# A change to a kernel

A Trainium2 kernel in raw Bass. Each change is traced through the code before it is run; then its result is given, and at the end why.

## The inputs

From the reference program:

~~~python
kernel_name = 'mk_decoder_preln_d2_seqx_r8_95ce6c'
~~~

The reference program's inputs, by name, type and shape:

~~~text
x: float32 [64, 128, 128]
ctx_512: float32 [64, 77, 64]
L0_attn_Wqkv: float32 [128, 384]
L0_attn_bqkv: float32 [384]
L0_attn_Wout: float32 [128, 128]
L0_attn_bout: float32 [128]
L0_attn_omega: float32 [2, 16, 8, 32]
L0_attn_quad_nodes: float32 [2]
L0_attn_quad_weights: float32 [2]
L0_xattn_Wq: float32 [128, 1024]
L0_xattn_Wk: float32 [64, 1024]
L0_xattn_Wv: float32 [64, 1024]
L0_xattn_Wo: float32 [1024, 128]
L0_xattn_bo: float32 [128]
L0_ffn_wqkv: float32 [2, 128, 1536]
L0_ffn_q_scale: float32 [2, 64]
L0_ffn_k_scale: float32 [2, 64]
L0_ffn_wo: float32 [2, 512, 128]
L0_ffn_ln_g: float32 [2, 128]
L0_ffn_ln_b: float32 [2, 128]
L0_ffn_w1: float32 [2, 128, 682]
L0_ffn_b1: float32 [2, 682]
L0_ffn_w2: float32 [2, 341, 128]
L0_ffn_b2: float32 [2, 128]
L1_attn_norm_weight: float32 [128]
L1_attn_fwd_W_in: float32 [772, 128]
L1_attn_fwd_conv_w: float32 [512, 4]
L1_attn_fwd_conv_b: float32 [512]
L1_attn_fwd_dt_bias: float32 [4]
L1_attn_fwd_A_log: float32 [4]
L1_attn_fwd_D: float32 [4]
L1_attn_fwd_norm_w: float32 [256]
L1_attn_fwd_W_out: float32 [128, 256]
L1_attn_bwd_W_in: float32 [772, 128]
L1_attn_bwd_conv_w: float32 [512, 4]
L1_attn_bwd_conv_b: float32 [512]
L1_attn_bwd_dt_bias: float32 [4]
L1_attn_bwd_A_log: float32 [4]
L1_attn_bwd_D: float32 [4]
L1_attn_bwd_norm_w: float32 [256]
L1_attn_bwd_W_out: float32 [128, 256]
L1_attn_proj_W: float32 [128, 256]
L1_attn_proj_b: float32 [128]
L1_xattn_Wq: float32 [128, 128]
L1_xattn_bq: float32 [128]
L1_xattn_Wk: float32 [64, 128]
L1_xattn_bk: float32 [128]
L1_xattn_Wv: float32 [64, 128]
L1_xattn_bv: float32 [128]
L1_xattn_Wo: float32 [128, 128]
L1_xattn_bo: float32 [128]
L1_ffn_W1: float32 [16, 128, 64]
L1_ffn_b1: float32 [16, 64]
L1_ffn_W2: float32 [16, 64, 128]
L1_ffn_b2: float32 [16, 128]
L1_ffn_Wr: float32 [128, 16]
L1_ffn_br: float32 [16]
~~~

## The kernel

This version passes the check below. Parts that the changes do not touch are left out, as marked.

~~~python
from contextlib import ExitStack
import numpy as np
import concourse.bass as bass
from concourse import mybir
F32 = mybir.dt.float32
ALU = mybir.AluOpType
ACT = mybir.ActivationFunctionType
AX = mybir.AxisListType.X
T = 128
C = 128
LN_EPS = 1e-5
class Steps:
# ... lines 13 to 20 left out
        for sem in self.sems:
            eng.sem_inc(sem, self.per_trip)
    def did(self, name, lane):
        n = lane % len(self.sems)
        order = self.orders[n]
        assert order[self.next[n]] == (name, lane), (order[self.next[n]], name, lane)
        self.next[n] = (self.next[n] + 1) % self.per_trip
        return self.sems[n], 1
    def at(self, name, trip, lane, ago=0):
        n = lane % len(self.sems)
        place = self.orders[n].index((name, lane)) + 1
        return self.sems[n], trip * self.per_trip + (self.per_trip * (1 - ago) + place)
class Batch:
    def __init__(self, base, trip=None, turn=2):
        self.base, self.trip, self.turn, self.lane, self.slot = base, trip, turn, base % 2, base % 4
# ... lines 36 to 44 left out
class Stage:
    def __init__(self, sem, names):
        self.sem, self.names, self.next = sem, names.split(), 0
    def start(self, eng):
        eng.sem_inc(self.sem, 2 * len(self.names))
    def did(self, name):
        assert self.names[self.next] == name, (self.names[self.next], name)
        self.next = (self.next + 1) % len(self.names)
        return self.sem, 1
    def at(self, name, b, ago=0):
        per = len(self.names)
        return self.sem, b.times(per, (2 - ago) * per + self.names.index(name) + 1)
def pipeline(eng, count, depth, step, turn=2):
    first = -(-depth // turn) * turn
    first += (count - first) % turn
    for n in range(first):
        step(lambda lag: Batch(n - lag) if n >= lag else None)
    with eng.Fori(0, (count - first) // turn) as trip:
        for n in range(first, first + turn):
# ... lines 64 to 78 left out
    def sem(self, name):
        self.sems.append(self.nc.alloc_semaphore(f"{self.prefix}_{name}"))
        return self.sems[-1]
# ... lines 82 to 95 left out
    g.after = m.sb("after", [128, 128])
# ... lines 97 to 126 left out
def both(m, name, shape):
    return [m.sb(f"{name}{lane}", shape) for lane in (0, 1)]
# ... lines 129 to 133 left out
def rsqrt_of_variance(sc, act, trip, l, rstd, mv, eps, ln="lnv", exp="rstd"):
# ... lines 135 to 137 left out
def linear_attention(nc, g):
# ... lines 139 to 141 left out
    with ExitStack() as stack:
# ... lines 143 to 152 left out
        stats, mv, rstd = both(m, "stats", [T, 6]), both(m, "mv", [T, 2]), both(m, "rstd", [T, 2])
# ... lines 154 to 186 left out
        pool_norm = Stage(m.sem("pool_norm"), "xb")
# ... lines 188 to 192 left out
        with nc.Block() as block:
            @block.sync
            def _(sp):
# ... lines 196 to 210 left out
                def step(at):
                    b = at(NORM)
                    if b:
                        src = flat(g.x[:, bass.ds(b.index if b.trip is None else sp.snap(b.index), 1), :])
                        sp.wait_ge(*pool_norm.at("xb", b, ago=2))
# ... lines 216 to 218 left out
            def _(gp):
# ... lines 220 to 227 left out
                pool_norm.start(gp)
# ... lines 229 to 232 left out
                def step(at):
                    b = at(NORM)
                    if b:
                        gp.wait_ge(*vec_norm.at("xn", b))
                        gp.tensor_tensor(flat(g.x[:, bass.ds(b.index, 1), :]), xin[b.lane][:], bout[:], ALU.add
                                         ).then_inc(*pool_norm.did("xb"))
# ... lines 239 to 248 left out
            def _(sc):
# ... lines 250 to 254 left out
                for stage in (act_norm, act_qkv, act_feat, act_out, act_last):
                    stage.start(sc)
# ... lines 257 to 306 left out
            def _(te):
                for stage in (pe_norm, pe_qkv, pe_feat, pe_score, pe_out, pe_last):
                    stage.start(te)
# ... lines 310 to 394 left out
            def _(v):
# ... lines 396 to 402 left out
                v.scalar_tensor_tensor(out=fbias[:, 0:1], in0=fbias[:, 1:2], scalar=0.5, in1=node[:], op0=ALU.mult,
                                       op1=ALU.subtract).then_inc(prep, 1)
# ... lines 405 to 407 left out
                scale = freq[:].unsqueeze(2).to_broadcast([C, R, M])
# ... lines 409 to 412 left out
                for stage in (vec_norm, vec_qkv, vec_feat, vec_mask, vec_out):
                    stage.start(v)
                v.wait_ge(prep, 8)
                def mask(b, u):
                    v.wait_ge(*pe_score.at(f"s{u}", b))
                    v.tensor_tensor(sm[b.lane][:, u].rearrange("p a i h t -> p (a i h) t"),
                                    score[:].rearrange("p a i t -> p (a i) t"),
                                    g.tri[:].unsqueeze(1).to_broadcast([T, 8, T]), ALU.mult
# ... lines 421 to 425 left out
                def step(at):
                    b = at(LAST)
                    if b:
# ... lines 429 to 435 left out
                        v.tensor_tensor(att[l][:].rearrange("p (h e) -> p h e", e=HD), pvT[:, :, 0:HD],
                                        rden[l][:, 1].unsqueeze(2).to_broadcast([T, H, HD]), ALU.mult
# ... lines 438 to 469 left out
                    if b:
                        l = b.lane
                        v.wait_ge(*act_norm.at("rstd", b))
                        v.tensor_scalar(xn[l][:], xin[l][:], mv[l][:, 0:1], rstd[l][:, 1:2], ALU.subtract, ALU.mult
                                        ).then_inc(*vec_norm.did("xn"))
                    b = at(QKV)
                    if b:
# ... lines 477 to 479 left out
                        v.tensor_tensor(qk, qk, ss[l][:, 2].unsqueeze(2).to_broadcast([T, 2 * H, HD]), ALU.mult
# ... lines 481 to 485 left out
                    if b:
                        one = flat(g.x[:, bass.ds(b.index, 1), :])
                        v.wait_ge(*pe_last.at("y", b))
                        v.tensor_tensor(one, one, feat[:, 1, 0:C], ALU.add).then_inc(*vec_out.did("x"))
# ... lines 490 to 493 left out
def cross_attention(nc, g):
    H, HD, CD, S = 16, 64, g.d["ctx_512"].shape[2], g.d["ctx_512"].shape[1]
# ... lines 496 to 498 left out
    with ExitStack() as stack:
# ... lines 500 to 572 left out
        stats, mv, rstd = both(m, "stats", [T, 6]), both(m, "mv", [T, 2]), both(m, "rstd", [T, 2])
# ... lines 574 to 601 left out
        pool_norm = Stage(m.sem("pool_norm"), "xb")
        pool_prob = Stage(m.sem("pool_prob"), "norm")
        NORM, TURN, KEY, SOFT, SUMS, PROB, OUT = range(7)
        NZERO = 1
        one = lambda b: flat(g.x[:, bass.ds(b.index, 1), :])
# ... lines 607 to 611 left out
        with nc.Block() as block:
# ... lines 613 to 632 left out
            def _(gp):
                gp.memset(eps[:], LN_EPS).then_inc(zeroed, 1)
                pool_norm.start(gp)
                pool_prob.start(gp)
                gp.wait_ge(loaded, 16)
                def step(at):
                    b = at(SUMS)
                    if b:
                        gp.wait_ge(*vec_sum.at("rsum", b))
                        gp.tensor_tensor(prob[b.slot][:], prob[b.slot][:],
                                         sm[b.lane][:, 1].unsqueeze(2).to_broadcast([T, H, S]), ALU.mult
                                         ).then_inc(*pool_prob.did("norm"))
                    b = at(NORM)
                    if b:
                        gp.wait_ge(*vec_norm.at("xn", b))
                        gp.tensor_tensor(one(b), one(b), bo[:], ALU.add).then_inc(*pool_norm.did("xb"))
                pipeline(gp, g.NB, OUT + 1, step, turn=4)
            @block.scalar
            def _(sc):
                sc.preload_act_table_set("natural_log_exp_and_others")
                for stage in (act_norm, act_turn, act_key, act_soft, act_prob, act_out):
                    stage.start(sc)
# ... lines 655 to 695 left out
            def _(te):
                for stage in (pe_turn, pe_key, pe_prob, pe_out):
                    stage.start(te)
# ... lines 699 to 704 left out
                def step(at):
# ... lines 706 to 718 left out
                    if b:
                        te.wait_ge(*pool_prob.at("norm", b))
# ... lines 721 to 769 left out
            def _(v):
                for stage in (vec_norm, vec_soft, vec_sum, vec_out):
                    stage.start(v)
                v.wait_ge(zeroed, NZERO)
                def step(at):
                    b = at(SOFT)
                    if b:
                        l = b.lane
                        two = lambda ap: ap[:, 0:2 * HB].rearrange("p (a h) -> p a h", a=2)
                        v.wait_ge(*pe_key.at("s", b))
                        v.tensor_reduce(two(mx[l]), wide_ps, AX, ALU.max).then_inc(*vec_soft.did("max0"))
                        v.tensor_reduce(mx[l][:, 2 * HB:H], tail_ps, AX, ALU.max).then_inc(*vec_soft.did("max1"))
                        v.wait_ge(*vec_soft.at("max0", b))
                        v.tensor_tensor(wide(prob[b.slot]), wide_ps,
                                        two(mx[l]).unsqueeze(3).to_broadcast([T, 2, HB, S]), ALU.subtract
                                        ).then_inc(*vec_soft.did("sub0"))
                        v.wait_ge(*vec_soft.at("max1", b))
                        v.tensor_tensor(tail(prob[b.slot]), tail_ps,
                                        mx[l][:, 2 * HB:H].unsqueeze(2).to_broadcast([T, H - 2 * HB, S]), ALU.subtract
                                        ).then_inc(*vec_soft.did("sub1"))
                    b = at(SUMS)
                    if b:
                        l = b.lane
                        v.wait_ge(*act_soft.at("exp", b))
                        v.wait_ge(*pool_prob.at("norm", b, ago=2))
                        v.tensor_reduce(sm[l][:, 0], prob[b.slot][:], AX, ALU.add).then_inc(*vec_sum.did("sum"))
                        v.wait_ge(*vec_sum.at("sum", b))
                        v.reciprocal(sm[l][:, 1], sm[l][:, 0]).then_inc(*vec_sum.did("rsum"))
                    b = at(NORM)
                    if b:
                        l = b.lane
                        v.bn_stats(stats[l][:], one(b)).then_inc(*vec_norm.did("stats"))
                        v.wait_ge(*vec_norm.at("stats", b))
                        v.memset(rstd[l][:, 1:2], 0.0)
                        v.bn_aggr(mv[l][:], stats[l][:]).then_inc(*vec_norm.did("mv"))
                    b = at(OUT)
                    if b:
                        v.wait_ge(*pe_out.at("y", b))
                        v.wait_ge(*pool_norm.at("xb", b))
                        v.tensor_tensor(one(b), one(b), y_ps[:, 0:C], ALU.add).then_inc(*vec_out.did("x"))
                    b = at(NORM)
                    if b:
                        l = b.lane
                        v.wait_ge(*act_norm.at("rstd", b))
                        v.wait_ge(*pe_turn.at("xnT", b, ago=2))
                        v.tensor_scalar(xn[l][:], one(b), mv[l][:, 0:1], rstd[l][:, 1:2], ALU.subtract, ALU.mult
                                        ).then_inc(*vec_norm.did("xn"))
                pipeline(v, g.NB, OUT + 1, step, turn=4)
QK_SCALE = 8.0
ROT_DIM = 64
def shape_tables():
    window, half = 64, np.arange(0, ROT_DIM, 2, dtype=np.float32)
    t = np.arange(T, dtype=np.float32)
    freqs = t[:, None] * (np.float32(1.0) / np.float32(10000.0) ** (half / ROT_DIM))[None, :]
    base = (half + 0.4 * ROT_DIM) / (1.4 * ROT_DIM)
    scale = base[None, :] ** ((t - T // 2) / float(window // 2))[:, None]
    rot = np.zeros((T, 2, 2, ROT_DIM), np.float32)
    for side, s in enumerate((scale * QK_SCALE, 1.0 / scale)):
        rot[:, side, 0] = np.concatenate([np.cos(freqs) * s] * 2, axis=-1)
        rot[:, side, 1] = np.concatenate([-np.sin(freqs) * s, np.sin(freqs) * s], axis=-1)
    return {"rot": rot}
def laid_out(inputs):
    return {"ctx_T": np.ascontiguousarray(np.swapaxes(np.asarray(inputs["ctx_512"]), 1, 2))}
def local_attention(nc, g, layer):
    H, HD = 8, ROT_DIM
    PAIRS, INNER, HALF = H // 2, H * HD, C // 2
    d = g.d
    first = layer == 0
    with ExitStack() as stack:
        m = Memory(nc, stack, f"l{layer}")
        wqkv = m.sb("wqkv", [C, 3, INNER])
        wo = m.sb("wo", [2 * HD, PAIRS, C])
        rot = m.sb("rot", [T, 2, 2, HD])
        qks = m.sb("qks", [T, 2, 2, HD])
# ... lines 844 to 849 stand in the diff
        sq, rc, rs = (both(m, n, [T, 2, H, HD]) for n in ("sq", "rc", "rs"))
        ss = both(m, "ss", [T, 3, 2 * H])
        val = [m.sb(f"val{i}", [T, H, HD]) for i in range(4)]
        qT, kT = both(m, "qT", [2 * HD, PAIRS, T]), both(m, "kT", [2 * HD, PAIRS, T])
        prob = [m.sb(f"prob{i}", [T, 2, PAIRS, T]) for i in range(4)]
        probT = both(m, "probT", [T, 2, PAIRS, T])
        mx, sm = both(m, "mx", [T, 2, PAIRS]), both(m, "sm", [T, 2, H])
        attT = both(m, "attT", [2 * HD, PAIRS, T])
        qk_ps = m.ps("qk_ps", [128, 2, 512])
        v_ps, att_ps = m.ps("v_ps", [128, 512]), m.ps("att_ps", [128, PAIRS, T])
        turn_ps = m.ps("turn_ps", [128, 2, PAIRS, T])
# ... lines 861 to 872 stand in the diff
        act_rot = Stage(m.sem("act_rot"), "sq ssm lnn rn")
        act_turn = Stage(m.sem("act_turn"), "qT kT")
        act_exp = Stage(m.sem("act_exp"), "exp")
        act_att = Stage(m.sem("act_att"), "pT0 pT1 oT")
        act_ln = Stage(m.sem("act_ln"), "lnv rstd")
        pe_hT = Stage(m.sem("pe_hT"), "hT")
        pe_qk = Stage(m.sem("pe_qk"), "qk")
        pe_score = Stage(m.sem("pe_score"), "qT kT v s")
        pe_att = Stage(m.sem("pe_att"), "pT0 pT1 pv ao")
# ... lines 882 to 887 stand in the diff
        wide = lambda ap: ap.rearrange("p a j t -> p (a j t)")
        with nc.Block() as block:
            @block.sync
            def _(sp):
                sp.dma_start(wqkv[:], d["L0_ffn_wqkv"][layer].rearrange("c (a n) -> c a n", a=3)).then_inc(loaded, 16)
                sp.dma_start(wo[:], d["L0_ffn_wo"][layer].rearrange("(j p) n -> p j n", p=128)).then_inc(loaded, 16)
                for side, name in enumerate(("L0_ffn_q_scale", "L0_ffn_k_scale")):
                    row = d[name][layer]
                    sp.dma_start(qks[:, side, 0], row_bc(row)).then_inc(loaded, 16)
                    sp.dma_start(qks[:, side, 1, 0:HD // 2], row_bc(row[HD // 2:HD])).then_inc(loaded, 16)
                    sp.dma_start(qks[:, side, 1, HD // 2:HD], row_bc(row[0:HD // 2])).then_inc(loaded, 16)
                sp.dma_start(rot[:], d["rot"]).then_inc(loaded, 16)
                sp.wait_ge(zeroed, NZERO)
                def shifted(b, buf, done):
                    index = b.index if b.trip is None else sp.snap(b.index)
                    low = flat(g.y[:, bass.ds(index, 1), 0:HALF])
                    high = flat(g.y[0:T - 1, bass.ds(index, 1), HALF:C])
                    def issue():
                        sp.dma_start(buf[b.lane][:, 0:HALF], low).then_inc(done[b.lane], 16)
                        sp.dma_start(buf[b.lane][1:T, HALF:C], high).then_inc(done[b.lane], 16)
                    return issue
                def step(at):
                    b = at(OUT)
                    if b:
                        issue = shifted(b, h2, h2_in)
                        sp.wait_ge(*vec_y.at("y", b))
                        issue()
                    b = at(READY)
# ... lines 916 to 922 stand in the diff
                pipeline(sp, g.NB, LN + 1, step, turn=4)
            @block.gpsimd
            def _(gp):
                gp.memset(eps[:], LN_EPS).then_inc(zeroed, 1)
                gp.memset(lnscale[:], 10.0 * float(np.log(2.0))).then_inc(zeroed, 1)
                for l in (0, 1):
                    gp.memset(h[l][:], 0.0).then_inc(zeroed, 1)
# ... lines 930 to 936 stand in the diff
                    if b:
                        l = b.lane
                        gp.wait_ge(*pool_sum.at("rot", b))
                        gp.wait_ge(*act_rot.at("rn", b))
# ... lines 941 to 952 stand in the diff
                        gp.wait_ge(*vec_rot.at("sin1", b))
                        gp.tensor_tensor(wide(rc[l][:]), wide(rc[l][:]), wide(rs[l][:]), ALU.add
                                         ).then_inc(*pool_sum.did("rot"))
                pipeline(gp, g.NB, LN + 1, step, turn=4)
            @block.scalar
            def _(sc):
                sc.preload_act_table_set("natural_log_exp_and_others")
                for stage in (act_in, act_hT, act_v, act_rot, act_turn, act_exp, act_att, act_ln):
                    stage.start(sc)
                sc.wait_ge(zeroed, NZERO)
                def step(at):
                    b = at(ATT)
                    if b:
                        sc.wait_ge(*pe_att.at("pv", b, ago=2))
                        for a in (0, 1):
                            sc.wait_ge(*pe_att.at(f"pT{a}", b))
                            sc.activation(probT[b.lane][:, a].rearrange("p j t -> p (j t)"),
                                          turn_ps[:, a].rearrange("p j t -> p (j t)"), ACT.Copy).then_inc(*act_att.did(f"pT{a}"))
                    b = at(LN)
                    if b:
                        l = b.lane
                        sc.wait_ge(*vec_ln.at("mv", b))
                        sc.activation(rstd[l][:, 0:1], mv[l][:, 1:2], ACT.Ln, bias=eps[:]).then_inc(*act_ln.did("lnv"))
                        sc.wait_ge(*act_ln.at("lnv", b))
                        sc.activation(rstd[l][:, 1:2], rstd[l][:, 0:1], ACT.Exp, scale=-0.5).then_inc(*act_ln.did("rstd"))
                    b = at(READY) if first else None
                    if b:
                        l = b.lane
                        sc.wait_ge(*vec_in.at("mv0", b))
                        sc.activation(rstd0[l][:, 0:1], mv0[l][:, 1:2], ACT.Ln, bias=eps[:]).then_inc(*act_in.did("lnv0"))
                        sc.wait_ge(*act_in.at("lnv0", b))
                        sc.activation(rstd0[l][:, 1:2], rstd0[l][:, 0:1], ACT.Exp, scale=-0.5).then_inc(*act_in.did("rstd0"))
                    b = at(QKV)
                    if b:
                        sc.wait_ge(*pe_qk.at("qk", b))
                        sc.wait_ge(*vec_rot.at("ss", b, ago=2))
                        sc.activation(wide(sq[b.lane][:]), qk_ps[:].rearrange("p a n -> p (a n)"), ACT.Square
                                      ).then_inc(*act_rot.did("sq"))
                    b = at(ATT)
                    if b:
                        sc.wait_ge(*pe_att.at("pv", b))
                        sc.activation(attT[b.lane][:].rearrange("p j t -> p (j t)"), att_ps[:].rearrange("p j t -> p (j t)"),
                                      ACT.Copy).then_inc(*act_att.did("oT"))
                    b = at(SCORE)
                    if b:
                        for a, (name, buf) in enumerate((("qT", qT), ("kT", kT))):
                            sc.wait_ge(*pe_score.at(name, b))
                            sc.activation(buf[b.lane][:].rearrange("p j t -> p (j t)"),
                                          turn_ps[:, a].rearrange("p j t -> p (j t)"), ACT.Copy).then_inc(*act_turn.did(name))
                        sc.wait_ge(*pe_score.at("v", b))
                        sc.activation(val[b.slot][:].rearrange("p h e -> p (h e)"), v_ps[:], ACT.Copy).then_inc(*act_v.did("v"))
                    b = at(QKV)
                    if b:
                        l = b.lane
                        sc.wait_ge(*vec_rot.at("ss", b))
                        sc.activation(ss[l][:, 0], ss[l][:, 0], ACT.Relu, bias=under[:]).then_inc(*act_rot.did("ssm"))
                        sc.wait_ge(*act_rot.at("ssm", b))
                        sc.activation(ss[l][:, 1], ss[l][:, 0], ACT.Ln, scale=2.0 ** 20, bias=floor[:]
                                      ).then_inc(*act_rot.did("lnn"))
                        sc.wait_ge(*act_rot.at("lnn", b))
                        sc.activation(ss[l][:, 2], ss[l][:, 1], ACT.Exp, scale=-0.5, bias=lnscale[:]
                                      ).then_inc(*act_rot.did("rn"))
                    b = at(TURN)
                    if b:
                        sc.wait_ge(*pe_hT.at("hT", b))
                        sc.activation(hT[b.slot][:], att_ps[:, 0], ACT.Copy).then_inc(*act_hT.did("hT"))
                    b = at(SOFT)
# ... lines 1020 to 1026 left out
                pipeline(sc, g.NB, LN + 1, step, turn=4)
            @block.tensor
            def _(te):
                for stage in (pe_hT, pe_qk, pe_score, pe_att):
                    stage.start(te)
                te.wait_ge(loaded, NLOAD)
                te.wait_ge(zeroed, NZERO)
                def step(at):
                    b = at(ATT)
                    if b:
                        te.wait_ge(*pool_prob.at("norm", b))
# ... lines 1038 to 1042 left out
                    if b:
                        te.wait_ge(*act_hT.at("hT", b))
                        te.wait_ge(*vec_rot.at("sin1", b, ago=1))
                        for a in (0, 1):
                            mm = te.matmul(qk_ps[:, a], hT[b.slot][:], wqkv[:, a], start=True, stop=True)
                        mm.then_inc(*pe_qk.did("qk"))
                    b = at(ATT)
                    if b:
                        l = b.lane
                        te.wait_ge(*act_att.at("pT1", b))
                        for j in range(PAIRS):
                            for a in (0, 1):
                                mm = te.matmul(att_ps[HD * a:HD * a + HD, j], val[b.slot][:, 2 * j + a], probT[l][:, a, j],
                                               start=True, stop=True)
                        mm.then_inc(*pe_att.did("pv"))
                    b = at(SCORE)
                    if b:
                        l = b.lane
                        te.wait_ge(*pool_norm.at("norm", b))
                        for a, name in enumerate(("qT", "kT")):
                            for j in range(PAIRS):
                                mm = te.transpose(turn_ps[:, a, j], rc[l][:, a, 2 * j:2 * j + 2].rearrange("p h e -> p (h e)"),
                                                  g.ident[:])
                            mm.then_inc(*pe_score.did(name))
                        if at(OUT):
                            te.wait_ge(*vec_y.at("y", at(OUT)))
                        te.matmul(v_ps[:], hT[b.slot][:], wqkv[:, 2], start=True, stop=True).then_inc(*pe_score.did("v"))
                    b = at(TURN)
                    if b:
                        te.wait_ge(h_in[b.lane], b.loaded(32))
                        if at(ATT):
                            te.wait_ge(*act_att.at("oT", at(ATT)))
                        te.transpose(att_ps[:, 0], h[b.lane][:], g.ident[:]).then_inc(*pe_hT.did("hT"))
                    b = at(SCORE)
                    if b:
                        l = b.lane
                        te.wait_ge(*act_turn.at("kT", b))
                        te.wait_ge(*vec_max.at("mask", b, ago=1))
                        for j in range(PAIRS):
                            for a in (0, 1):
                                rows = slice(HD * a, HD * a + HD)
                                mm = te.matmul(score_ps[:, a, j], qT[l][rows, j], kT[l][rows, j], start=True, stop=True)
                        mm.then_inc(*pe_score.did("s"))
                    b = at(ATT)
                    if b:
                        te.wait_ge(*act_att.at("oT", b))
                        if at(SCORE):
                            te.wait_ge(*act_v.at("v", at(SCORE)))
                        elif at(OUT):
                            te.wait_ge(*vec_y.at("y", at(OUT)))
                        for j in range(PAIRS):
                            mm = te.matmul(v_ps[:, 0:C], attT[b.lane][:, j], wo[:, j], start=(j == 0), stop=(j == PAIRS - 1))
                        mm.then_inc(*pe_att.did("ao"))
                pipeline(te, g.NB, LN + 1, step, turn=4)
            @block.vector
            def _(v):
                v.wait_ge(loaded, NLOAD)
                v.tensor_tensor(rot[:], rot[:], qks[:], ALU.mult).then_inc(prep, 1)
                for stage in (vec_in, vec_rot, vec_max, vec_sum, vec_y, vec_ln):
                    stage.start(v)
                v.wait_ge(prep, 1)
                def step(at):
                    b = at(SOFT)
                    if b:
                        v.wait_ge(*pe_score.at("s", b))
                        v.tensor_tensor(prob[b.slot][:].rearrange("p a j t -> p (a j) t"),
                                        score_ps[:].rearrange("p a j t -> p (a j) t"),
                                        g.local[:].unsqueeze(1).to_broadcast([T, H, T]), ALU.add
                                        ).then_inc(*vec_max.did("mask"))
# ... lines 1112 to 1117 stand in the diff
                        l = b.lane
                        v.wait_ge(*vec_max.at("mask", b))
                        v.tensor_reduce(mx[l][:], prob[b.slot][:], AX, ALU.max, negate=True
                                        ).then_inc(*vec_max.did("max"))
                    b = at(SUMS)
                    if b:
                        l = b.lane
                        v.wait_ge(*act_exp.at("exp", b))
                        v.wait_ge(*pool_prob.at("norm", b, ago=2))
                        v.tensor_reduce(sm[l][:, 0], prob[b.slot][:].rearrange("p a j t -> p (a j) t"), AX, ALU.add
                                        ).then_inc(*vec_sum.did("sum"))
                        v.wait_ge(*vec_sum.at("sum", b))
                        v.reciprocal(sm[l][:, 1], sm[l][:, 0]).then_inc(*vec_sum.did("rsum"))
                    b = at(QKV)
                    if b:
                        l = b.lane
                        tab = lambda trig, part: rot[:, :, trig, part].unsqueeze(2).to_broadcast([T, 2, H, part.stop - part.start])
                        lo, hi, whole = slice(0, HD // 2), slice(HD // 2, HD), slice(0, HD)
                        qk = qk_ps[:].rearrange("p a (h e) -> p a h e", e=HD)
                        v.wait_ge(*act_rot.at("sq", b))
                        v.wait_ge(*act_rot.at("rn", b, ago=2))
                        v.tensor_reduce(ss[l][:, 0], sq[l][:].rearrange("p a h e -> p (a h) e"), AX, ALU.add
                                        ).then_inc(*vec_rot.did("ss"))
                        v.wait_ge(*pe_score.at("kT", b, ago=2))
# ... lines 1142 to 1160 stand in the diff
                        v.bn_stats(stats0[l][:], one(g.x, b)).then_inc(*vec_in.did("st0"))
                        v.wait_ge(*vec_in.at("st0", b))
                        v.memset(rstd0[l][:, 1:2], 0.0)
                        v.bn_aggr(mv0[l][:], stats0[l][:]).then_inc(*vec_in.did("mv0"))
                    b = at(OUT)
                    if b:
                        l = b.lane
                        v.wait_ge(h2_in[l], b.loaded(32))
                        v.bn_stats(stats[l][:], h2[l][:]).then_inc(*vec_ln.did("st"))
                        v.wait_ge(*vec_ln.at("st", b))
                        v.memset(rstd[l][:, 1:2], 0.0)
                        v.bn_aggr(mv[l][:], stats[l][:]).then_inc(*vec_ln.did("mv"))
                pipeline(v, g.NB, LN + 1, step, turn=4)
def gated_mlp(nc, g, layer):
    HID = g.d["L0_ffn_w2"].shape[1]
    CH = -(-HID // 128)
    M = [min(128, HID - 128 * c) for c in range(CH)]
    N = 2 * T
    TRIPS = g.NB // 4
    d = g.d
    last = layer == 1
    with ExitStack() as stack:
        m = Memory(nc, stack, f"m{layer}")
        w1 = m.sb("w1", [C, 2, HID])
        b1 = m.sb("b1", [128, 2, CH])
        w2 = m.sb("w2", [128, CH, C])
        b2 = m.sb("b2", [T, C])
        lng, lnb = m.sb("lng", [C, 1]), m.sb("lnb", [C, 1])
        hin, ysum = (both(m, n, [T, 2, C]) for n in ("hin", "ysum"))
        hT = both(m, "hT", [C, N])
        gl, u = both(m, "gl", [128, CH, N]), both(m, "u", [128, CH, N])
        ps = [m.ps(f"ps{l}", [128, 4, 512]) for l in (0, 1)]
        loaded, zeroed = m.sem("loaded"), m.sem("zeroed")
        h_in = [m.sem(f"h_in{l}") for l in (0, 1)]
        vec = Steps([m.sem("vec_done")], ["hT", " ".join(f"u{c}" for c in range(CH)), "yb yx y" if last else "yb y"])
        act = Steps([m.sem("act_done")], [" ".join(f"g{c}" for c in range(CH))])
        pe = Steps([m.sem("pe_done")], ["hT", "ag", "o"])
        NZERO, NLOAD = 5, 16 * (6 + 2 * CH)
        with nc.Block() as block:
            @block.sync
            def _(sp):
                sp.wait_ge(zeroed, NZERO)
                sp.dma_start(w1[:], d["L0_ffn_w1"][layer].rearrange("c (a n) -> c a n", a=2)).then_inc(loaded, 16)
                sp.dma_start(b2[:], row_bc(d["L0_ffn_b2"][layer])).then_inc(loaded, 16)
                sp.dma_start(lng[:], d["L0_ffn_ln_g"][layer].unsqueeze(1)).then_inc(loaded, 16)
                sp.dma_start(lnb[:], d["L0_ffn_ln_b"][layer].unsqueeze(1)).then_inc(loaded, 16)
                whole = (CH - 1) * 128
                sp.dma_start(w2[:, 0:CH - 1], d["L0_ffn_w2"][layer, 0:whole].rearrange("(c p) n -> p c n", p=128)
                             ).then_inc(loaded, 16)
                sp.dma_start(w2[0:M[-1], CH - 1], d["L0_ffn_w2"][layer, whole:HID]).then_inc(loaded, 16)
                for c in range(CH):
                    for a in (0, 1):
                        row = d["L0_ffn_b1"][layer, HID * a + 128 * c:HID * a + 128 * c + M[c]]
                        sp.dma_start(b1[0:M[c], a, c:c + 1], row.unsqueeze(1)).then_inc(loaded, 16)
                with sp.Fori(0, TRIPS) as trip:
                    for l in (0, 1):
                        b = sp.snap(trip * 4 + 2 * l)
                        src = g.hn[:, bass.ds(b, 2), :]
                        sp.wait_ge(*pe.at("hT", trip, l, ago=1))
                        sp.dma_start(hin[l][:], src).then_inc(h_in[l], 16)
            @block.gpsimd
            def _(gp):
                gp.memset(w2[:], 0.0).then_inc(zeroed, 1)
                for l in (0, 1):
                    gp.memset(u[l][:, CH - 1], 0.0).then_inc(zeroed, 1)
                    gp.memset(gl[l][:, CH - 1], 0.0).then_inc(zeroed, 1)
            @block.scalar
            def _(sc):
                act.start(sc)
                sc.wait_ge(zeroed, NZERO)
                sc.wait_ge(loaded, NLOAD)
# ... lines 1232 to 1238 left out
            def _(te):
# ... lines 1240 to 1242 left out
                with te.Fori(0, TRIPS) as trip:
                    for l in (0, 1):
# ... lines 1245 to 1248 left out
                        mm.then_inc(*pe.did("hT", l))
                    for l in (0, 1):
                        te.wait_ge(*vec.at("hT", trip, l))
                        for c in range(CH):
                            for a in (0, 1):
                                mm = te.matmul(ps[l][0:M[c], c, N * a:N * a + N], w1[:, a, 128 * c:128 * c + M[c]],
                                               hT[l][:], start=True, stop=True)
# ... lines 1256 to 1264 left out
            def _(v):
# ... lines 1266 to 1268 left out
                with v.Fori(0, TRIPS) as trip:
                    for l in (0, 1):
                        v.wait_ge(*pe.at("hT", trip, l))
                        v.tensor_scalar(hT[l][:], ps[l][:, 3, 0:N], lng[:, 0:1], lnb[:, 0:1], ALU.mult, ALU.add
                                        ).then_inc(*vec.did("hT", l))
# ... lines 1274 to 1279 left out
                    for l in (0, 1):
                        v.wait_ge(*pe.at("o", trip, l))
                        two = lambda ap: ap[:, bass.ds(trip * 4 + 2 * l, 2), :]
                        v.tensor_tensor(ysum[l][:], ps[l][:, 3, N:2 * N].rearrange("p (i c) -> p i c", c=C),
                                        b2[:].unsqueeze(1).to_broadcast([T, 2, C]), ALU.add).then_inc(*vec.did("yb", l))
# ... lines 1285 to 1290 left out
def local_transformer(nc, g):
    with ExitStack() as stack:
        m = Memory(nc, stack, "lt")
        g.y, g.hn = m.sb("y", [T, g.NB, C]), m.sb("hn", [T, g.NB, C])
# ... lines 1295 to 1297 left out
def mamba(nc, g):
# ... lines 1299 to 1306 left out
    with ExitStack() as stack:
# ... lines 1308 to 1423 left out
        stats, mv, rstd = both(m, "stats", [T, 6]), both(m, "mv", [T, 2]), both(m, "rstd", [T, 2])
# ... lines 1425 to 1457 left out
        pool_norm = Stage(m.sem("pool_norm"), "xp xr")
# ... lines 1459 to 1461 left out
        one = lambda b: flat(g.x[:, bass.ds(b.index, 1), :])
        two = lambda ap: ap.rearrange("p a c -> p (a c)")
        by_dir = lambda ap: ap.rearrange("p (k h) t -> p k h t", k=DIRS)
        per_step = lambda ap: ap.rearrange("p (k h) -> p k h", k=DIRS).unsqueeze(3).to_broadcast([T, DIRS, NH, T])
        per_head = lambda ap: ap.unsqueeze(2).to_broadcast([T, DIRS, NH, T])
        with nc.Block() as block:
            @block.gpsimd
            def _(gp):
                for l in (0, 1):
                    gp.memset(xT[l][:], 0.0).then_inc(zeroed, 1)
                for stage in (pool_norm, pool_dt, pool_seg):
                    stage.start(gp)
                def step(at):
                    b = at(SEG)
                    if b:
# ... lines 1477 to 1480 left out
                        gp.tensor_tensor(heads(xdt[b.lane][:]), heads(xs[b.lane][:]),
                                         dt[b.lane][:].unsqueeze(2).to_broadcast([T, HEADS, HD]), ALU.mult
                                         ).then_inc(*pool_seg.did("xdt"))
                    b = at(NORM)
                    if b:
                        gp.wait_ge(*vec_norm.at("xn", b))
                        gp.tensor_tensor(r[b.lane][:], r[b.lane][:], projb[:], ALU.add).then_inc(*pool_norm.did("xp"))
                        gp.wait_ge(*pool_norm.at("xp", b))
                        gp.tensor_tensor(one(b), one(b), r[b.lane][:], ALU.add).then_inc(*pool_norm.did("xr"))
# ... lines 1490 to 1497 left out
            def _(sc):
                for stage in (act_norm, act_turn, act_dt, act_proj, act_seg, act_out):
                    stage.start(sc)
# ... lines 1501 to 1561 left out
            def _(te):
                for stage in (pe_turn, pe_proj, pe_seg, pe_out):
                    stage.start(te)
# ... lines 1565 to 1651 left out
            def _(v):
                for stage in (vec_norm, vec_dt, vec_x, vec_seg, vec_out):
                    stage.start(v)
# ... lines 1655 to 1682 left out
                def step(at):
# ... lines 1684 to 1691 left out
                    if b:
                        l = b.lane
                        v.bn_stats(stats[l][:], one(b)).then_inc(*vec_norm.did("stats"))
# ... lines 1695 to 1721 left out
                    if b:
                        l = b.lane
                        v.wait_ge(*pool_norm.at("xr", b, ago=2))
                        v.tensor_scalar(r[l][:], one(b), mv[l][:, 0:1], rstd[l][:, 1:2], ALU.subtract, ALU.mult
# ... lines 1726 to 1738 left out
                    if b:
                        l = b.lane
                        v.wait_ge(*act_out.at("rs", b))
                        v.wait_ge(*pool_norm.at("xr", b))
                        v.scalar_tensor_tensor(out=acc[l][:], in0=out_ps[:, 0:C], scalar=scale[l][:, 1, 0:1], in1=one(b),
                                               op0=ALU.mult, op1=ALU.add).then_inc(*vec_out.did("acc"))
                        v.wait_ge(*vec_out.at("acc", b))
                        v.scalar_tensor_tensor(out=one(b), in0=out_ps[:, C:2 * C], scalar=scale[l][:, 1, 1:2], in1=acc[l][:],
# ... lines 1747 to 1754 left out
def context_attention(nc, g):
    H, HD, CD, S = 16, 8, g.d["ctx_512"].shape[2], g.d["ctx_512"].shape[1]
# ... lines 1757 to 1759 left out
    with ExitStack() as stack:
# ... lines 1761 to 1766 left out
        stats, mv, rstd = both(m, "stats", [T, 6]), both(m, "mv", [T, 2]), both(m, "rstd", [T, 2])
# ... lines 1768 to 1795 left out
        pool_norm = Stage(m.sem("pool_norm"), "xb")
# ... lines 1797 to 1799 left out
        one = lambda b: flat(g.x[:, bass.ds(b.index, 1), :])
        with nc.Block() as block:
# ... lines 1802 to 1817 left out
            def _(gp):
# ... lines 1819 to 1830 left out
                pool_norm.start(gp)
# ... lines 1832 to 1834 left out
                def step(at):
                    b = at(KEY)
                    if b:
# ... lines 1838 to 1840 left out
                        gp.tensor_tensor(kblock[l][:], kT[l][:].unsqueeze(1).to_broadcast([C, 4, S]),
                                         gmask[:].unsqueeze(2).to_broadcast([C, 4, S]), ALU.mult).then_inc(*pool_key.did("kb"))
                    b = at(NORM)
                    if b:
                        gp.wait_ge(*vec_norm.at("xn", b))
                        gp.tensor_tensor(one(b), one(b), bo[:], ALU.add).then_inc(*pool_norm.did("xb"))
                pipeline(gp, g.NB, OUT + 2, step, turn=4)
            @block.scalar
            def _(sc):
                sc.preload_act_table_set("natural_log_exp_and_others")
                for stage in (act_norm, act_turn, act_key, act_soft, act_prob, act_out):
                    stage.start(sc)
# ... lines 1853 to 1898 left out
            def _(te):
                for stage in (pe_turn, pe_key, pe_prob, pe_out):
                    stage.start(te)
# ... lines 1902 to 1978 left out
            def _(v):
                for stage in (vec_norm, vec_key, vec_soft, vec_out):
                    stage.start(v)
# ... lines 1982 to 1985 left out
                def step(at):
# ... lines 1987 to 1994 left out
                    if b:
# ... lines 1996 to 1998 left out
                        v.wait_ge(*pool_norm.at("xb", b))
                        v.tensor_tensor(one(b), one(b), qkv_ps[:, 0:C], ALU.add).then_inc(*vec_out.did("x"))
                    b = at(SOFT)
                    if b:
# ... lines 2003 to 2005 left out
                        v.tensor_tensor(prob[l][:].rearrange("p (a h) s -> p a h s", a=4), scores,
                                        four(mx[l][:]).unsqueeze(3).to_broadcast([T, 4, 4, S]), ALU.subtract
                                        ).then_inc(*vec_soft.did("sub"))
                    b = at(NORM)
                    if b:
                        l = b.lane
                        v.bn_stats(stats[l][:], one(b)).then_inc(*vec_norm.did("stats"))
# ... lines 2013 to 2022 left out
                    if b:
# ... lines 2024 to 2028 left out
                        v.tensor_tensor(att[l][:].rearrange("p (h e) -> p h e", e=HD), pvT[:, :, 0:HD],
                                        rden[l][:].unsqueeze(2).to_broadcast([T, H, HD]), ALU.mult
                                        ).then_inc(*vec_out.did("att"))
                    b = at(NORM)
                    if b:
# ... lines 2034 to 2036 left out
                        v.tensor_scalar(xn[l][:], one(b), mv[l][:, 0:1], rstd[l][:, 1:2], ALU.subtract, ALU.mult
# ... lines 2038 to 2043 left out
def experts(nc, g):
    E, HID, K = 16, 64, 2
    N = E * HID
# ... lines 2047 to 2049 left out
    with ExitStack() as stack:
# ... lines 2051 to 2058 left out
        stats, mv, rstd = both(m, "stats", [T, 6]), both(m, "mv", [T, 2]), both(m, "rstd", [T, 2])
# ... lines 2060 to 2082 left out
        pool_norm = Stage(m.sem("pool_norm"), "xr")
# ... lines 2084 to 2086 left out
        one = lambda b: flat(g.x[:, bass.ds(b.index, 1), :])
        with nc.Block() as block:
# ... lines 2089 to 2097 left out
            def _(gp):
# ... lines 2099 to 2102 left out
                pool_norm.start(gp)
                pool_hid.start(gp)
                def step(at):
                    b = at(ROUTE)
                    if b:
                        l = b.lane
                        gp.wait_ge(*vec_hid.at("hb", b))
                        gp.tensor_tensor(hid[l][:], hid[l][:], gate[l][:].unsqueeze(2).to_broadcast([T, E, HID]), ALU.mult
                                         ).then_inc(*pool_hid.did("hid"))
                    b = at(NORM)
                    if b:
                        gp.wait_ge(*vec_norm.at("xn", b))
                        gp.tensor_tensor(one(b), one(b), xn[b.lane][:], ALU.add).then_inc(*pool_norm.did("xr"))
                pipeline(gp, g.NB, LAST + 1, step)
            @block.scalar
            def _(sc):
                sc.preload_act_table_set("natural_log_exp_and_others")
                for stage in (act_norm, act_turn, act_out):
                    stage.start(sc)
                sc.wait_ge(zeroed, NZERO)
                def step(at):
# ... lines 2124 to 2131 left out
                    if b:
# ... lines 2133 to 2135 left out
                        for u in (0, 1):
                            sc.wait_ge(*pe_out.at(f"hT{u}", b))
                            sc.activation(hidT[l][:, 4 * u:4 * u + 4].rearrange("p j t -> p (j t)"),
                                          turn_ps[:, 4 * u:4 * u + 4].rearrange("p j t -> p (j t)"), ACT.Relu
                                          ).then_inc(*act_out.did(f"hT{u}"))
# ... lines 2141 to 2146 left out
            def _(te):
                for stage in (pe_turn, pe_route, pe_out):
                    stage.start(te)
                te.wait_ge(loaded, NLOAD)
                def step(at):
# ... lines 2152 to 2174 left out
                    if b:
                        l = b.lane
                        te.wait_ge(*pool_hid.at("hid", b))
                        for u in (0, 1):
# ... lines 2179 to 2181 left out
                            mm.then_inc(*pe_out.did(f"hT{u}"))
# ... lines 2183 to 2185 left out
                        for j in range(CH):
                            if j % 4 == 0:
                                te.wait_ge(*act_out.at(f"hT{j // 4}", b))
# ... lines 2189 to 2192 left out
            def _(v):
                for stage in (vec_norm, vec_route, vec_hid, vec_out):
                    stage.start(v)
                v.wait_ge(loaded, NLOAD)
                v.wait_ge(zeroed, NZERO)
                def step(at):
                    b = at(NORM)
                    if b:
                        l = b.lane
                        v.bn_stats(stats[l][:], one(b)).then_inc(*vec_norm.did("stats"))
# ... lines 2203 to 2206 left out
                    if b:
                        v.wait_ge(*pe_out.at("y", b))
                        v.wait_ge(*pool_norm.at("xr", b))
                        v.tensor_tensor(one(b), one(b), y_ps[:, 0:C], ALU.add).then_inc(*vec_out.did("x"))
# ... lines 2211 to 2224 left out
                    if b:
# ... lines 2226 to 2228 left out
                        v.wait_ge(*pool_norm.at("xr", b, ago=2))
                        v.tensor_scalar(xn[l][:], one(b), mv[l][:, 0:1], rstd[l][:, 1:2], ALU.subtract, ALU.mult
                                        ).then_inc(*vec_norm.did("xn"))
                    b = at(ROUTE)
                    if b:
# ... lines 2234 to 2241 left out
                        v.tensor_tensor(gate[l][:], gate[l][:], logit[l][:, 0:E], ALU.subtract
# ... lines 2243 to 2258 left out
def decoder(nc, inputs, out):
    g = Globals()
    g.d, g.out, g.NB = inputs, out, inputs["x"].shape[0]
    with ExitStack() as scope:
        g.stored = Memory(nc, scope, "st").sem("stored")
# ... lines 2264 to 2280 left out
~~~

## The check

Each version is built for the chip and then run in the instruction-level simulator with its race detector on. The run must end, and the outputs must be finite and agree with the reference within bounds. A version can fail by a data race, a semaphore race, a deadlock, NaN or inf, wrong values, a read of memory that it has not written, or a refusal by the build. The simulator fills memory that was never written with NaN and refuses most reads of bytes that still belong to an earlier tile.

## Change 1, to the kernel above

~~~diff
--- before.py
+++ after.py
@@ -844,6 +844,7 @@
         eps, lnscale = m.sb("eps", [128, 1]), m.sb("lnscale", [128, 1])
         under, floor = m.sb("under", [128, 1]), m.sb("floor", [128, 1])
         stats, mv, rstd = both(m, "stats", [T, 6]), both(m, "mv", [T, 2]), both(m, "rstd", [T, 2])
+        off, off0 = both(m, "off", [T, C]), both(m, "off0", [T, C])
         stats0, mv0, rstd0 = both(m, "stats0", [T, 6]), both(m, "mv0", [T, 2]), both(m, "rstd0", [T, 2])
         h, h2 = both(m, "h", [T, C]), both(m, "h2", [T, C])
         hT = [m.sb(f"hT{i}", [C, T]) for i in range(4)]
@@ -861,12 +862,12 @@
         score_ps = m.ps("score_ps", [128, 2, PAIRS, T])
         loaded, zeroed, prep = m.sem("loaded"), m.sem("zeroed"), m.sem("prep")
         h_in, h2_in = m.lanes("h_in"), m.lanes("h2_in")
-        vec_in = Stage(m.sem("vec_in"), "st0 mv0 y0")
+        vec_in = Stage(m.sem("vec_in"), "st0 mv0")
         vec_rot = Stage(m.sem("vec_rot"), "ss cos sin0 sin1")
         vec_max = Stage(m.sem("vec_max"), "mask max")
         vec_sum = Stage(m.sem("vec_sum"), "sum rsum")
         vec_y = Stage(m.sem("vec_y"), "y")
-        vec_ln = Stage(m.sem("vec_ln"), "st mv hn")
+        vec_ln = Stage(m.sem("vec_ln"), "st mv")
         act_in = Stage(m.sem("act_in"), "lnv0 rstd0")
         act_hT = Stage(m.sem("act_hT"), "hT")
         act_v = Stage(m.sem("act_v"), "v")
@@ -882,6 +883,8 @@
         pool_sum = Stage(m.sem("pool_sum"), "rot")
         pool_norm = Stage(m.sem("pool_norm"), "norm")
         pool_prob = Stage(m.sem("pool_prob"), "norm")
+        pool_in = Stage(m.sem("pool_in"), "c0 y0")
+        pool_ln = Stage(m.sem("pool_ln"), "c hn")
         LOAD, READY, TURN, QKV, SCORE, SOFT, SUMS, ATT, OUT, LN = range(10)
         NZERO, NLOAD = 8, 16 * 9
         one = lambda ap, b: flat(ap[:, bass.ds(b.index, 1), :])
@@ -916,7 +919,7 @@
                     if b:
                         issue = shifted(b, h, h_in)
                         if first:
-                            sp.wait_ge(*vec_in.at("y0", b))
+                            sp.wait_ge(*pool_in.at("y0", b))
                         else:
                             sp.wait_ge(*pe_hT.at("hT", b, ago=2))
                         issue()
@@ -930,7 +933,7 @@
                     gp.memset(h2[l][:], 0.0).then_inc(zeroed, 1)
                 gp.memset(under[:], -1e-24).then_inc(zeroed, 1)
                 gp.memset(floor[:], 1e-24 * 2.0 ** 20).then_inc(zeroed, 1)
-                for stage in (pool_sum, pool_norm, pool_prob):
+                for stage in (pool_sum, pool_norm, pool_prob, pool_in, pool_ln):
                     stage.start(gp)
                 def step(at):
                     b = at(SCORE)
@@ -941,12 +944,31 @@
                         gp.tensor_tensor(rc[l][:].rearrange("p a h e -> p (a h) e"), rc[l][:].rearrange("p a h e -> p (a h) e"),
                                          ss[l][:, 2].unsqueeze(2).to_broadcast([T, 2 * H, HD]), ALU.mult
                                          ).then_inc(*pool_norm.did("norm"))
+                    b = at(READY) if first else None
+                    if b:
+                        l = b.lane
+                        gp.wait_ge(*act_in.at("rstd0", b))
+                        gp.tensor_tensor(off0[l][:], one(g.x, b), mv0[l][:, 0:1].to_broadcast([T, C]), ALU.subtract
+                                         ).then_inc(*pool_in.did("c0"))
+                        gp.wait_ge(*pool_in.at("c0", b))
+                        gp.wait_ge(*pe_hT.at("hT", b, ago=2))
+                        gp.tensor_tensor(one(g.y, b), off0[l][:], rstd0[l][:, 1:2].to_broadcast([T, C]), ALU.mult
+                                         ).then_inc(*pool_in.did("y0"))
                     b = at(SUMS)
                     if b:
                         gp.wait_ge(*vec_sum.at("rsum", b))
                         heads = prob[b.slot][:].rearrange("p a j t -> p (a j) t")
                         gp.tensor_tensor(heads, heads, sm[b.lane][:, 1].unsqueeze(2).to_broadcast([T, H, T]), ALU.mult
                                          ).then_inc(*pool_prob.did("norm"))
+                    b = at(LN)
+                    if b:
+                        l = b.lane
+                        gp.wait_ge(*act_ln.at("rstd", b))
+                        gp.tensor_tensor(off[l][:], h2[l][:], mv[l][:, 0:1].to_broadcast([T, C]), ALU.subtract
+                                         ).then_inc(*pool_ln.did("c"))
+                        gp.wait_ge(*pool_ln.at("c", b))
+                        gp.tensor_tensor(one(g.hn, b), off[l][:], rstd[l][:, 1:2].to_broadcast([T, C]), ALU.mult
+                                         ).then_inc(*pool_ln.did("hn"))
                     b = at(QKV)
                     if b:
                         l = b.lane
@@ -1112,6 +1134,7 @@
                     b = at(OUT)
                     if b:
                         v.wait_ge(*pe_att.at("ao", b))
+                        v.wait_ge(*pool_ln.at("hn", b, ago=2))
                         v.tensor_tensor(one(g.y, b), one(g.y, b), v_ps[:, 0:C], ALU.add).then_inc(*vec_y.did("y"))
                     b = at(SOFT)
                     if b:
@@ -1142,19 +1165,6 @@
                         v.tensor_tensor(rc[l][:], qk, tab(0, whole), ALU.mult).then_inc(*vec_rot.did("cos"))
                         v.tensor_tensor(rs[l][:, :, :, lo], qk[:, :, :, hi], tab(1, lo), ALU.mult).then_inc(*vec_rot.did("sin0"))
                         v.tensor_tensor(rs[l][:, :, :, hi], qk[:, :, :, lo], tab(1, hi), ALU.mult).then_inc(*vec_rot.did("sin1"))
-                    b = at(LN)
-                    if b:
-                        l = b.lane
-                        v.wait_ge(*act_ln.at("rstd", b))
-                        v.tensor_scalar(one(g.hn, b), h2[l][:], mv[l][:, 0:1], rstd[l][:, 1:2], ALU.subtract, ALU.mult
-                                        ).then_inc(*vec_ln.did("hn"))
-                    b = at(READY) if first else None
-                    if b:
-                        l = b.lane
-                        v.wait_ge(*act_in.at("rstd0", b))
-                        v.wait_ge(*pe_hT.at("hT", b, ago=2))
-                        v.tensor_scalar(one(g.y, b), one(g.x, b), mv0[l][:, 0:1], rstd0[l][:, 1:2], ALU.subtract, ALU.mult
-                                        ).then_inc(*vec_in.did("y0"))
                     b = at(LOAD) if first else None
                     if b:
                         l = b.lane
~~~

### Trace

1. The hunks, in the diff's order.
- Buffers: `off`, `off0` are added, two lanes each of [T, C] fp32, which is 4 x 512 = 2048 bytes per partition.
- Stages: `vec_in` shrinks from "st0 mv0 y0" to "st0 mv0", and `vec_ln` from "st mv hn" to "st mv".
- Stages: `pool_in` "c0 y0" and `pool_ln` "c hn" are new, with a semaphore each.
- Sync: the READY wait becomes `pool_in.at("y0", b)`.
- GpSimd: the two new stages are started. A READY block (subtract into `off0`, multiply into `g.y`) goes after SCORE. An LN block (subtract into `off`, multiply into `g.hn`) goes after SUMS.
- Vector: OUT gains a wait on `pool_ln.at("hn", b, ago=2)`. The LN and READY blocks are removed together with their waits on `act_ln` "rstd", `act_in` "rstd0" and `pe_hT` ago=2.

2. Stage arithmetic. `start` adds 2 * len(names), and `at` uses the same list length. For `pool_in`, per = 2: start gives 4, c0 of batch 0 gives 5, y0 gives 6, and `at("y0", 0)` is (2-0)*2+1+1 = 6. For `vec_in`, per = 2: "mv0" of batch 0 is 4+1+1 = 6, after increments st0 = 5 and mv0 = 6. For `pool_ln`, `at("hn", b, ago=2)` for batch 0 is 2, already met by the start value 4. Each semaphore has one incrementing engine. The `did` order c0, y0 and c, hn matches the lists. The printed code holds no remaining wait on `vec_in` "y0" or `vec_ln` "hn". The counts agree.

3. Operand legality. The new instructions are `gp.tensor_tensor` with SBUF inputs and SBUF outputs: `g.x`, `mv0`, `off0`, `rstd0`, `g.y`, `h2`, `mv`, `off`, `rstd`, `g.hn`. None is a PSUM tensor, so the Trainium skill's PSUM page, which bars GpSimd from PSUM, is respected. The [T, 1] operands are broadcast to [T, C], in the way other GpSimd operands are broadcast along the free dimension. Growth of 2 KiB is small, and the total cannot be formed from the printed lines.

4. Does the move of `g.y` leave the vector OUT add unordered? The chain is y0 on GpSimd, then the sync wait on `pool_in` "y0", the DMA into `h[lane]`, `h_in`, the PE transpose "hT", and so on to `pe_att` "ao", which vector awaits before reading `g.y`. The READY DMA's reads of `g.y` are also complete through `h_in`. The DMA's overwrite of `h[lane]` needs the transpose of batch b-2 to be done; GpSimd waits for `pe_hT` ago=2 before y0, and sync waits for y0. Both orders hold.

5. The read of `off0` follows c0 through `gp.wait_ge(*pool_in.at("c0", b))`. The Trainium skill's GPSIMD page says consecutive Pool instructions are no barrier between cores; here the wait is present. Reuse of `off0[l]` by batch b+2 is a write after GpSimd's own read of the same partitions, and GpSimd's wait on `pool_in` "c0" of batch b+1, which comes after y0 of batch b, stands between them. The same holds for `off`, with `pool_ln` "c" and hn.

6. LN side: who protects `mv[l]`, `rstd[l]` and `h2[l]` for reuse by batch b+2? Vector at OUT of b+2 first waits for `pool_ln` "hn" of batch b, then does `vec_y` "y". The later OUT block with `v.memset(rstd[l][:, 1:2], 0.0)` and `bn_aggr(mv[l])` is further down the same queue, so it is gated. The DMA into `h2[l]` waits for `vec_y` "y" of b+2, which comes after that wait. "hn" waits for "c", so the subtract's reads are done too. The LN side is closed by the added line. For deadlock: b+2 in OUT is at step b+10, while hn of b is at step b+9 on GpSimd, so no cycle appears there.

7. READY side: who protects `mv0[l]` and `rstd0[l]`? Vector in LOAD of batch b runs `bn_stats`, waits for its own "st0", then `v.memset(rstd0[l][:, 1:2], 0.0)`, then `bn_aggr(mv0[l])`. After the change the readers are ACT (`mv0[l][:, 1:2]`), which also writes `rstd0[l]`, and GpSimd (`mv0[l][:, 0:1]` and `rstd0[l][:, 1:2]`). Before the change vector itself waited in READY for `act_in` "rstd0" and was the last reader. That wait left with the block. Is there another?

8. First steps on the vector queue. LOAD = 0, READY = 1, QKV = 3, SOFT = 5, SUMS = 6, OUT = 8.
- Step 0: LOAD 0, lane 0. Waits: `vec_in` st0 only.
- Step 1: LOAD 1, lane 1. Waits: its own st0 only.
- Step 2: LOAD 2, lane 0. `if b` is false for QKV, SOFT, SUMS and OUT. Waits: its own st0 only.
So vector may reach `memset(rstd0[0][:, 1:2])` and `bn_aggr(mv0[0])` of batch 2 while batch 0 is still being handled elsewhere.

9. The other side for batch 0: ACT waits for `vec_in.at("mv0", 0)` = 6, reads `mv0[0]`, and writes `rstd0[0][:, 0:1]` and then `[:, 1:2]`. GpSimd then waits for "rstd0", reads `mv0[0][:, 0:1]`, waits for "c0", and reads `rstd0[0][:, 1:2]`. Nothing returns from either engine to vector before step 2's LOAD. The memset conflicts with ACT's write and GpSimd's read of the same column, and `bn_aggr` conflicts with ACT's and GpSimd's reads of `mv0[0]`. No semaphore orders these pairs.

10. Does the steady state close it? In a middle step s = n+2, vector's QKV wait for "sq" leads to ACT, which earlier in that step waited for `pe_att` "pT" of batch n-5. That leads to `pool_prob` "norm" of n-5, issued by GpSimd at step n+1 after READY of n. An indirect path may exist once ATT is active (n at least 5), but not at steps 2 to 6. The startup gap remains, and it is in layer 0, where `first` is true.

11. Weighing. The unordered accesses to `mv0` and `rstd0` exist on every schedule from vector's step 2. Overwritten statistics could also spoil `g.y`, but the detector is met first by the conflicting accesses. Semaphore counts, LN ordering and operand legality hold. The forecast is a data race on `mv0[0]`/`rstd0[0]` between vector and ACT or GpSimd in layer 0.

Verdict before the run: it fails with a data race (chance of passing: 4 in 100).

### Result

The version failed with a data race.

~~~text
RaceCondition: Single-core race (core 0)
WRITE(l0_rstd00) without proper synchronization with prior op WRITE(l0_rstd00) which is Activation instruction #1221, but this WRITE is only synchronized with Activation instructions through #1219.
Prior Instruction I-4226 : ACT Activation wait:S[l0_act_in]>=5 out=[dt.float32@l0_rstd00_set+1:[[2, 128], [1, 1]]] in=[dt.float32@l0_rstd00_set:[[2, 128], [1, 1]], 0, -0.5, 0] func=ActivationFunctionType.Exp  update:S[l0_act_in]++1
Current Instruction I-5925 : DVE Memset wait:S[l0_vec_in]>=9 out=[dt.float32@l0_rstd00_set+1:[[2, 128], [1, 1]]] mode=Const constant=0 
~~~

## Trying a fix

Steps 7 to 9 hold: `l0_vec_in>=9` marks the DVE memset of batch 2, and `l0_act_in>=5` marks ACT's `Exp` write of batch 0. One wait on `pool_in` "y0", ago=2, before the memset closes both lanes; LN already has its counterpart.

~~~diff
--- before.py
+++ after.py
@@ -1171,4 +1171,5 @@
                         v.bn_stats(stats0[l][:], one(g.x, b)).then_inc(*vec_in.did("st0"))
                         v.wait_ge(*vec_in.at("st0", b))
+                        v.wait_ge(*pool_in.at("y0", b, ago=2))
                         v.memset(rstd0[l][:, 1:2], 0.0)
                         v.bn_aggr(mv0[l][:], stats0[l][:]).then_inc(*vec_in.did("mv0"))
~~~

For batch 2 the count is 6, reached at y0 of batch 0, after `c0` and ACT's "rstd0". Both `memset` and `bn_aggr` then follow every old reader and writer. Batches 0 and 1 ask for 2 and 4, met by the start value 4. In step b, y0 of b-2 belongs to GpSimd's step b-1, so no cycle appears. A hidden second race in the moved blocks is the remaining risk, judged small. Chance of passing: 91 in 100.

The patched version passed the check.

The pass confirms that the added wait leaves no race, deadlock or wrong value in this run, the moved LN and READY blocks included; the patched version was not run on a chip. It cures the fault and keeps the whole change. What it gives up is an overlap: vector's memset and `bn_aggr` for a batch can no longer run beside GpSimd's READY work two batches back.

## Why change 1 failed

The deciding rule is in the Trainium skill's architecture overview: engines are ordered only by semaphores, and unsynchronised access to one memory is a real hazard. Before the change, vector's READY block gave the order against ACT: it waited for "rstd0" ahead of the next LOAD of that lane in vector's own queue. Vector was also the last reader, and its wait on its own "st0" in that LOAD covered its read. A chip could let GpSimd multiply batch 0 by the memset's zero, or let ACT or GpSimd read batch 2's variance or mean for batch 0 (not run).

The trace in hindsight. The forecast was right, and by the real cause. Step 7 asked what replaced the removed `act_in` wait, and steps 8 and 9 decided it. Step 2's values rest on `b.times`, whose body is left out; the message's >=9 and >=5 agree with them. Step 10 left the steady state open as a possible indirect path, and the result does not settle it. The LN side closed in step 6 is unchanged in the patched version, whose pass supports that closure. The GpSimd reads of `mv0` and `rstd0` that the trace also named are ordered in the patched version by the same added wait.

To carry over. When a block that reads a reused buffer moves to another engine, check whether its removed wait also guarded the next overwrite of that buffer by the old engine. Trace the first reuse during pipeline fill as well as the steady state, since stages that are not yet active lend no indirect order.
